# A change to a kernel

A Trainium2 kernel in raw Bass. Each change is traced through the code before it is run; then its result is given, and at the end why.

## The inputs

The reference program's inputs, by name, type and shape:

~~~text
x: float32 [16, 128, 256]
ctx_2048: float32 [16, 128, 256]
mask_BxS2_bk0: bool [16, 128]
L0_xattn_wq: float32 [256, 256]
L0_xattn_bq: float32 [256]
L0_xattn_wkv: float32 [512, 256]
L0_xattn_bkv: float32 [512]
L0_xattn_wp: float32 [256, 256]
L0_xattn_bp: float32 [256]
L0_ffn_attn_norm_w: float32 [256]
L0_ffn_q_w: float32 [2048, 256]
L0_ffn_k_w: float32 [512, 256]
L0_ffn_v_w: float32 [512, 256]
L0_ffn_o_w: float32 [256, 2048]
L0_ffn_q_norm_w: float32 [128]
L0_ffn_k_norm_w: float32 [128]
L0_ffn_ffn_norm_w: float32 [256]
L0_ffn_gate_w: float32 [8, 256]
L0_ffn_wg: float32 [8, 176, 256]
L0_ffn_wu: float32 [8, 176, 256]
L0_ffn_wd: float32 [8, 256, 176]
L1_ffn_w_gate: float32 [1024, 256]
L1_ffn_w_up: float32 [1024, 256]
L1_ffn_w_down: float32 [256, 1024]
L1_ffn_subln_weight: float32 [1024]
L2_xattn_q_w: float32 [256, 256]
L2_xattn_q_b: float32 [256]
L2_xattn_k_w: float32 [256, 256]
L2_xattn_k_b: float32 [256]
L2_xattn_v_w: float32 [256, 256]
L2_xattn_v_b: float32 [256]
L2_xattn_k_img_w: float32 [256, 256]
L2_xattn_k_img_b: float32 [256]
L2_xattn_v_img_w: float32 [256, 256]
L2_xattn_v_img_b: float32 [256]
L2_xattn_o_w: float32 [256, 256]
L2_xattn_o_b: float32 [256]
L2_xattn_norm_q_w: float32 [256]
L2_xattn_norm_k_w: float32 [256]
L2_xattn_norm_k_img_w: float32 [256]
L2_ffn_A: float32 [64, 16, 256]
L2_ffn_B: float32 [64, 256, 16]
L2_ffn_W: float32 [256, 256]
L2_ffn_bias: float32 [256]
L3_xattn_Wq: float32 [256, 256]
L3_xattn_bq: float32 [256]
L3_xattn_Wkv: float32 [256, 512]
L3_xattn_bkv: float32 [512]
L3_xattn_Wp: float32 [256, 256]
L3_xattn_bp: float32 [256]
L3_ffn_gate_w: float32 [8, 256]
L3_ffn_expert_gate: float32 [8, 176, 256]
L3_ffn_expert_up: float32 [8, 176, 256]
L3_ffn_expert_down: float32 [8, 256, 176]
L3_ffn_shared_gate: float32 [352, 256]
L3_ffn_shared_up: float32 [352, 256]
L3_ffn_shared_down: float32 [256, 352]
~~~

## The kernel

This version passes the check below. Parts that the changes do not touch are left out, as marked.

~~~python
from contextlib import ExitStack
import concourse.bass as bass
from concourse import mybir
F32 = mybir.dt.float32
BF16 = mybir.dt.bfloat16
U8 = mybir.dt.uint8
ALU = mybir.AluOpType
ACT = mybir.ActivationFunctionType
X = mybir.AxisListType.X
RMAX = bass.bass_isa.ReduceOp.max
RADD = bass.bass_isa.ReduceOp.add
P = 128
B = 16
D = 256
DC = D // P
NH, HD = 16, 16
GH, GKV, GD = 16, 4, 128
E, I, ISH = 8, 176, 352
EI = E * I
F = 1024
AR, RR = 64, 16
PAIR = 2
NI = B // PAIR
# ... lines 24 to 40 left out
    at = sum(layout[k] for k in names[:names.index(name)])
    return arena[:, at:at + layout[name]]
def semaphores(nc, ctx, phase, names):
    return {k: ctx.enter_context(nc.semaphore(phase + k)) for k in names.split()}
# ... lines 45 to 49 left out
def tiles(eng, t):
    n = [t * PAIR + (j + 1) for j in range(PAIR)]
    return n if isinstance(t, int) else [eng.snap(x) for x in n]
def overlapped(eng, body):
    body(0, None)
    with eng.Fori(1, NI) as i:
        body(i, eng.snap(i - 1))
    body(None, NI - 1)
def halves(eng, front, back):
    def half(t):
        n = tiles(eng, t) if t is not None else None
        def run(stage, *js):
            if t is not None:
                for j in js:
                    stage(j, n, t + 1)
        return run
    return half(front), half(back)
def loads_ahead(sp, load, store, start_next):
    load(0)
    load(1)
    start_next()
    with sp.Fori(2, NI) as i:
        load(i)
        store(sp.snap(i - 2))
    store(NI - 2)
    store(NI - 1)
# ... lines 76 to 78 left out
def credit(nc, k, sems, **first):
    for c, (name, count) in enumerate(first.items()):
        nc.vector.memset(k["scratch"][:, 8 + c:9 + c], 0.0).then_inc(sems[name], count)
def xatt0(nc, k, x_in, x_out, ctx_T, arena, load_next):
    with ExitStack() as ctx:
        def sb(name, shape, dt=F32):
            return ctx.enter_context(nc.sbuf_tensor("xatt0_" + name, shape, dt))
        def w(name):
            return part(arena, W_XATT0, name)
# ... lines 88 to 94 left out
        S = k["psum"][:, 0:4, :].rearrange("p g (c m) -> p g c m", c=4)
        TP = k["psum"][:, 4:6, :].rearrange("p r (c m) -> p r c m", c=4)
        V = k["psum"][:, 4:6, :]
        M = k["psum"][:, 6:8, :]
# ... lines 99 to 103 left out
        xt = sb("xt", [P, PAIR, D])
# ... lines 105 to 107 left out
        sm = sb("sm", [P, PAIR, 8])
        xn = sb("xn", [P, PAIR, D])
        xb = sb("xb", [P, PAIR, D])
        xr = sb("xr", [P, PAIR, D])
        xT = sb("xT", [P, PAIR, DC, P])
# ... lines 113 to 125 left out
            def load(t):
                for j in range(PAIR):
                    sp.wait_ge(s["v"], t * PAIR + 1)
                    sp.wait_ge(s["biased"], t * PAIR + 1)
                    sp.dma_start(ct[:, j], ctx_T[t * PAIR + j]).then_inc(s[f"c_loaded{j}"], 16)
                    sp.dma_start(xt[:, j], x_in[t * PAIR + j]).then_inc(s[f"x_loaded{j}"], 16)
            def store(t):
                m = tiles(sp, t)
                for j in range(PAIR):
                    sp.wait_ge(s["y"], m[j] + 1)
                    sp.dma_start(x_out[t * PAIR + j], y[:, j]).then_inc(s[f"stored{j}"], 16)
# ... lines 137 to 151 left out
                        nc.gpsimd.tensor_tensor(sm[:, j, 1:2], sm[:, j, 0:1], k["neg_half"][:], ALU.pow).then_inc(s["rstd"], 1)
# ... lines 153 to 164 left out
            def turned_x(j, n, t):
                act.wait_ge(s["xT_psum"], n[j])
                nc.scalar.copy(xT[:, j], M[:, j, 0:DC * P]).then_inc(s["xT"], 1)
# ... lines 168 to 177 left out
            def body(front, back):
                f, b = halves(act, front, back)
                for j in range(PAIR):
                    b(exp, j)
                    f(turned_x, j)
                    b(turned_p, j)
                b(turned_o, 0, 1)
# ... lines 185 to 216 left out
                nc.vector.tensor_scalar(sm[:, j, 0:1], mv[:, j, 1:2], 1e-5, None, ALU.add).then_inc(s["var"], 1)
            def quantise(j, n, turn):
                dve.wait_ge(s["rstd"], n[j])
                nc.vector.tensor_scalar(xn[:, j], xt[:, j], mv[:, j, 0:1], sm[:, j, 1:2], ALU.subtract, ALU.mult).then_inc(s["normed"], 1)
# ... lines 221 to 271 left out
            def body(front, back):
                f, b = halves(dve, front, back)
                f(norm, 0, 1)
                b(softmax, 0)
                f(keys, 0)
                f(quantise, 0, 1)
                b(softmax, 1)
                f(keys, 1)
                b(output, 0)
                f(values, 0, 1)
                b(output, 1)
                f(queries, 0, 1)
                b(residual, 0, 1)
            overlapped(dve, body)
        @block.tensor
        def _(pe):
# ... lines 288 to 291 left out
                        last = nc.tensor.transpose(TP[:, m, oc * DC + ic], wi[:, m * DC + oc, ic * P:(ic + 1) * P], k["ident"][:])
            last.then_inc(s["wt_psum"], 1)
            pe.wait_ge(s["wt_done"], 3)
            def keys(j, n, turn):
                pe.wait_ge(s[f"c_loaded{j}"], turn * 16)
                wk = w("wk").rearrange("p (c o) -> p c o", c=DC)
# ... lines 298 to 307 left out
            def turn_x(j, n, turn):
                pe.wait_ge(s["quantised"], n[j])
                pe.wait_ge(s["kT"], n[j])
                for ic in range(DC):
                    last = nc.tensor.transpose(M[:, j, ic * P:(ic + 1) * P], xn[:, j, ic * P:(ic + 1) * P], k["ident"][:])
                last.then_inc(s["xT_psum"], 1)
# ... lines 314 to 338 left out
                        last = nc.tensor.transpose(TP[:, g % 2, c], pr[:, j, g, c], k["ident"][:])
# ... lines 340 to 350 left out
                    last = nc.tensor.transpose(M[:, j, ic * P:(ic + 1) * P], o[:, j, ic * P:(ic + 1) * P], k["ident"][:])
# ... lines 352 to 357 left out
            def body(front, back):
# ... lines 359 to 376 left out
def gqa(nc, k, x_in, hid_out, arena, load_next):
    HQK = GH + GKV
    GROUPS = HQK // 4 + GH // 4
    SEQ = PAIR * GROUPS
    with ExitStack() as ctx:
        def sb(name, shape, dt=F32):
            return ctx.enter_context(nc.sbuf_tensor("gqa_" + name, shape, dt))
        def w(name):
            return part(arena, W_GQA, name)
# ... lines 386 to 391 left out
        TP = k["psum"][:, 4:6, :].rearrange("p r (c m) -> p r c m", c=4)
        M = k["psum"][:, 6:8, :]
# ... lines 394 to 396 left out
        xt = sb("xt", [P, PAIR, D])
        st = sb("st", [P, PAIR, 6])
        mv = sb("mv", [P, PAIR, 2])
        sm = sb("sm", [P, PAIR, 8])
        xn = sb("xn", [P, PAIR, D])
        xr = sb("xr", [P, PAIR, D])
# ... lines 403 to 416 left out
        def _(sp):
            def load(t):
                for j in range(PAIR):
                    sp.wait_ge(s["normed"], t * PAIR + 1)
                    sp.dma_start(xt[:, j], x_in[t * PAIR + j]).then_inc(s[f"x_loaded{j}"], 16)
            def store(t):
                m = tiles(sp, t)
                for j in range(PAIR):
                    sp.wait_ge(s["y"], m[j] + 1)
                    sp.dma_start(hid_out[t * PAIR + j], y[:, j]).then_inc(s[f"stored{j}"], 16)
            start_next, finish_next = load_next
# ... lines 428 to 432 left out
        def _(pool):
# ... lines 434 to 438 left out
            def body(front, back):
# ... lines 440 to 443 left out
                        nc.gpsimd.tensor_tensor(sm[:, j, 1:2], sm[:, j, 0:1], k["neg_half"][:], ALU.pow).then_inc(s["rstd"], 1)
                    for j in range(PAIR):
                        pool.wait_ge(s["ms_eps"], n[j])
                        nc.gpsimd.tensor_tensor(sm[:, j, 5:6], sm[:, j, 4:5], k["neg_half"][:], ALU.pow).then_inc(s["rms"], 1)
                    for j in range(PAIR):
                        pool.wait_ge(s["q_eps"], n[j])
                        nc.gpsimd.tensor_tensor(nq[:, j, 1], nq[:, j, 0], k["neg_half"][:].to_broadcast([P, HQK]), ALU.pow).then_inc(s["q_rms"], 1)
# ... lines 451 to 460 left out
        def _(act):
# ... lines 462 to 494 left out
            def body(front, back):
# ... lines 496 to 519 left out
        def _(dve):
# ... lines 521 to 531 left out
            def norm(j, n, turn):
# ... lines 533 to 537 left out
                nc.vector.tensor_scalar(sm[:, j, 0:1], mv[:, j, 1:2], 1e-5, None, ALU.add).then_inc(s["var"], 1)
# ... lines 539 to 541 left out
                nc.vector.tensor_scalar(xn[:, j], xt[:, j], mv[:, j, 0:1], sm[:, j, 1:2], ALU.subtract, ALU.mult).then_inc(s["normed"], 1)
# ... lines 543 to 550 left out
                nc.vector.scalar_tensor_tensor(h[:, j], xn[:, j], sm[:, j, 5:6], w("norm"), ALU.mult, ALU.mult).then_inc(s["scaled"], 1)
# ... lines 552 to 579 left out
            def residual(j, n, turn):
# ... lines 581 to 584 left out
            def body(front, back):
# ... lines 586 to 603 left out
        def _(pe):
            pe.wait_ge(s["mask_made"], 2)
            wk, wv, wq = (w(m).rearrange("p (c o) -> p c o", c=DC) for m in ("wk", "wv", "wq"))
# ... lines 607 to 610 left out
                    last = nc.tensor.transpose(M[:, j, ic * P:(ic + 1) * P], h[:, j, ic * P:(ic + 1) * P], k["ident"][:])
# ... lines 612 to 638 left out
                        last = nc.tensor.transpose(TP[:, (first + g) % 2, c], buf[:, j, 4 * g + c], k["ident"][:])
# ... lines 640 to 674 left out
            def body(front, back):
# ... lines 676 to 706 left out
def moe(nc, k, layout, x_in, src_in, out, arena, load_next):
# ... lines 708 to 711 left out
    CH = [(c, min(512, G - c)) for c in range(0, G, 512)]
    TG = -(-DN // 4)
    SEQ = PAIR * len(CH)
    with ExitStack() as ctx:
        def sb(name, shape, dt=F32):
            return ctx.enter_context(nc.sbuf_tensor(("moe0_" if first else "moe3_") + name, shape, dt))
        def w(name):
            return part(arena, layout, name)
# ... lines 720 to 725 left out
        TP = k["psum"][:, 4:6, :].rearrange("p r (c m) -> p r c m", c=4)
        M = k["psum"][:, 6:8, :]
        index = sb("index", [P, 2, E])
        xt = sb("xt", [P, PAIR, D])
# ... lines 730 to 732 left out
        sm = sb("sm", [P, PAIR, 12])
# ... lines 734 to 768 left out
                    nc.gpsimd.tensor_tensor(sm[:, j, 1:2], sm[:, j, 0:1], k["neg_half"][:], ALU.pow).then_inc(s["rstd"], 1)
# ... lines 770 to 775 left out
        def _(act):
            with act.Fori(0, NI) as i:
# ... lines 778 to 802 left out
                def store(j):
                    act.wait_ge(s["y"], n[j] + 1)
                    act.dma_start(out[i * PAIR + j], y[:, j]).then_inc(s[f"stored{j}"], 16)
# ... lines 806 to 811 left out
        def _(dve):
# ... lines 813 to 834 left out
                    nc.vector.tensor_scalar(sm[:, j, 0:1], sm[:, j, 2:3], 1e-6, None, ALU.add).then_inc(s["var"], 1)
                else:
                    nc.vector.tensor_scalar(sm[:, j, 0:1], mv[:, j, 1:2], 1e-5, None, ALU.add).then_inc(s["var"], 1)
            def norm(j, n, turn):
                dve.wait_ge(s["rstd"], n[j])
                if first:
                    nc.vector.scalar_tensor_tensor(tok[:, j], ht[:, j], sm[:, j, 1:2], w("norm"), ALU.mult, ALU.mult).then_inc(s["tok"], 1)
# ... lines 842 to 849 left out
            def route(j, n, turn):
# ... lines 851 to 885 left out
            def residual(j, n, turn):
# ... lines 887 to 901 left out
        def _(pe):
# ... lines 903 to 905 left out
            with pe.Fori(0, NI) as i:
# ... lines 907 to 910 left out
                        last = nc.tensor.transpose(M[:, j, ic * P:(ic + 1) * P], ht[:, j, ic * P:(ic + 1) * P], k["ident"][:])
# ... lines 912 to 921 left out
                        last = nc.tensor.transpose(M[:, j, ic * P:(ic + 1) * P], tok[:, j, ic * P:(ic + 1) * P], k["ident"][:])
# ... lines 923 to 943 left out
                            last = nc.tensor.transpose(TP[0:size, q % 2, c % 4], h[:, j, c * P:c * P + size], k["ident"][:])
                        last.then_inc(s["turned"], 1)
                def down(j):
# ... lines 947 to 956 left out
def xmask(nc, k, x_in, x_out, ctx_T, ctx_rows, masks, load_next):
    with ExitStack() as ctx:
        def sb(name, shape, dt=F32):
            return ctx.enter_context(nc.sbuf_tensor("xmask_" + name, shape, dt))
# ... lines 961 to 964 left out
        M = k["psum"][:, 6:8, :]
        xt = sb("xt", [P, PAIR, D])
# ... lines 967 to 973 left out
        sm = sb("sm", [P, PAIR, 8])
        xn = sb("xn", [P, PAIR, D])
        xT = sb("xT", [P, PAIR, DC, P])
# ... lines 977 to 995 left out
                    nc.gpsimd.tensor_tensor(sm[:, j, 1:2], sm[:, j, 0:1], k["neg_half"][:], ALU.pow).then_inc(s["rstd"], 1)
        @block.scalar
        def _(act):
            with act.Fori(0, NI) as i:
# ... lines 1000 to 1003 left out
                def turned_x(j):
                    act.wait_ge(s["xT_psum"], n[j])
                    nc.scalar.copy(xT[:, j], M[:, j, 0:DC * P]).then_inc(s["xT"], 1)
# ... lines 1007 to 1013 left out
                def store(j):
                    act.wait_ge(s["y"], n[j] + 1)
                    act.dma_start(x_out[i * PAIR + j], y[:, j]).then_inc(s[f"stored{j}"], 16)
# ... lines 1017 to 1022 left out
        def _(dve):
            credit(nc, k, s, y=1, stored0=16, stored1=16)
            def norm(j, n, turn):
# ... lines 1026 to 1030 left out
                nc.vector.tensor_scalar(sm[:, j, 0:1], mv[:, j, 1:2], 1e-5, None, ALU.add).then_inc(s["var"], 1)
# ... lines 1032 to 1035 left out
            def scaled(j, n, turn):
                dve.wait_ge(s["rstd"], n[j])
                nc.vector.tensor_scalar(xn[:, j], xt[:, j], mv[:, j, 0:1], sm[:, j, 1:2], ALU.subtract, ALU.mult).then_inc(s["normed"], 1)
# ... lines 1039 to 1047 left out
                nc.vector.tensor_scalar(sm[:, j, 3:4], sm[:, j, 2:3], -(D ** -0.5), None, ALU.mult).then_inc(s["bias"], 1)
# ... lines 1049 to 1054 left out
            def residual(j, n, turn):
# ... lines 1056 to 1065 left out
        def _(pe):
            with pe.Fori(0, NI) as i:
                n, turn = tiles(pe, i), pe.snap(i + 1)
                def turn_x(j):
                    pe.wait_ge(s["normed"], n[j])
                    for ic in range(DC):
                        last = nc.tensor.transpose(M[:, j, ic * P:(ic + 1) * P], xn[:, j, ic * P:(ic + 1) * P], k["ident"][:])
                    last.then_inc(s["xT_psum"], 1)
# ... lines 1074 to 1081 left out
                    nc.tensor.transpose(M[:, j, P:2 * P], pr[:, j], k["ident"][:]).then_inc(s["pT_psum"], 1)
# ... lines 1083 to 1085 left out
                    nc.tensor.matmul(M[:, j, D:2 * D], pT[:, j], cr[:, j], start=True, stop=True).then_inc(s["y_psum"], 1)
# ... lines 1087 to 1091 left out
def bit(nc, k, x_in, x_out, arena, load_next):
    FC = F // P
    HALF = F // 2
    CH = 2
    SEQ = PAIR * CH
    with ExitStack() as ctx:
        def sb(name, shape, dt=F32):
            return ctx.enter_context(nc.sbuf_tensor("bit_" + name, shape, dt))
        def w(name):
            return part(arena, W_BIT, name)
# ... lines 1102 to 1108 left out
        M = k["psum"][:, 6:8, :]
        MB = M.rearrange("p j c -> p (j c)").bitcast(BF16).rearrange("p (j c) -> p j c", j=PAIR)
        TP = k["psum"][:, 4:6, :].rearrange("p j c -> p (j c)").bitcast(BF16).rearrange("p (j c m) -> p j c m", j=PAIR, m=P)
        ws = sb("ws", [P, 6, 3])
        wt = sb("wt", [P, DC * F])
        wb = sb("wb", [P, 3, DC * F], BF16)
        xt = sb("xt", [P, PAIR, D])
        st = sb("st", [P, PAIR, 6])
        mv = sb("mv", [P, PAIR, 2])
        sm = sb("sm", [P, PAIR, 24])
        xn = sb("xn", [P, PAIR, D])
        xq = sb("xq", [P, PAIR, D], BF16)
        xT = sb("xT", [P, PAIR, DC, P], BF16)
# ... lines 1122 to 1144 left out
                    nc.gpsimd.tensor_tensor(sm[:, j, 1:2], sm[:, j, 0:1], k["neg_half"][:], ALU.pow).then_inc(s["rstd"], 1)
# ... lines 1146 to 1150 left out
                    nc.gpsimd.tensor_tensor(sm[:, j, 12:13], sm[:, j, 11:12], k["neg_half"][:], ALU.pow).then_inc(s["rstd2"], 1)
        @block.scalar
        def _(act):
            with act.Fori(0, NI) as i:
                n = tiles(act, i)
                def turned_x(j):
                    act.wait_ge(s["xT_psum"], n[j])
                    nc.scalar.copy(xT[:, j], MB[:, j, 0:DC * P]).then_inc(s["xT"], 1)
# ... lines 1159 to 1166 left out
                def squares(j):
                    act.wait_ge(s["act_g"], n[j])
                    nc.scalar.activation(a[:, j], a[:, j], ACT.Square, accum_out=sm[:, j, 8:9]).then_inc(s["squares"], 1)
# ... lines 1170 to 1172 left out
                def store(j):
                    act.wait_ge(s["y"], n[j] + 1)
                    act.dma_start(x_out[i * PAIR + j], y[:, j]).then_inc(s[f"stored{j}"], 16)
# ... lines 1176 to 1181 left out
        def _(dve):
# ... lines 1183 to 1202 left out
            def norm(j, n, turn):
# ... lines 1204 to 1208 left out
                nc.vector.tensor_scalar(sm[:, j, 0:1], mv[:, j, 1:2], 1e-5, None, ALU.add).then_inc(s["var"], 1)
            def quantise(j, n, turn):
                dve.wait_ge(s["rstd"], n[j])
                nc.vector.tensor_scalar(xn[:, j], xt[:, j], mv[:, j, 0:1], sm[:, j, 1:2], ALU.subtract, ALU.mult).then_inc(s["normed"], 1)
# ... lines 1213 to 1260 left out
            def residual(j, n, turn):
# ... lines 1262 to 1276 left out
        def _(pe):
# ... lines 1278 to 1280 left out
            with pe.Fori(0, NI) as i:
                n = tiles(pe, i)
                def turn_x(j):
                    pe.wait_ge(s["quantised"], n[j])
                    for ic in range(DC):
                        last = nc.tensor.transpose(MB[:, j, ic * P:(ic + 1) * P], xq[:, j, ic * P:(ic + 1) * P], k["ident_b"][:])
                    last.then_inc(s["xT_psum"], 1)
# ... lines 1288 to 1301 left out
                def down(j):
# ... lines 1303 to 1311 left out
def xatt2(nc, k, x_in, x_out, ctx_T, arena, load_next):
    GROUPS = 2 + 4
    SEQ = PAIR * GROUPS
    with ExitStack() as ctx:
        def sb(name, shape, dt=F32):
            return ctx.enter_context(nc.sbuf_tensor("xatt2_" + name, shape, dt))
        def w(name):
            return part(arena, W_XATT2, name)
# ... lines 1320 to 1324 left out
        TP = k["psum"][:, 4:6, :].rearrange("p r (c m) -> p r c m", c=4)
        V = k["psum"][:, 4:6, :]
# ... lines 1327 to 1335 left out
        xn = sb("xn", [P, PAIR, D])
        xb = sb("xb", [P, PAIR, D])
        xr = sb("xr", [P, PAIR, D])
        xT = sb("xT", [P, PAIR, DC, P])
# ... lines 1340 to 1353 left out
        def _(sp):
            def load(t):
                for j in range(PAIR):
                    sp.wait_ge(s["v"], t * PAIR + 1)
                    sp.wait_ge(s["biased"], t * PAIR + 1)
                    sp.dma_start(ct[:, j], ctx_T[t * PAIR + j]).then_inc(s[f"c_loaded{j}"], 16)
                    sp.dma_start(xt[:, j], x_in[t * PAIR + j]).then_inc(s[f"x_loaded{j}"], 16)
            def store(t):
                m = tiles(sp, t)
                for j in range(PAIR):
                    sp.wait_ge(s["y"], m[j] + 1)
                    sp.dma_start(x_out[t * PAIR + j], y[:, j]).then_inc(s[f"stored{j}"], 16)
            start_next, finish_next = load_next
# ... lines 1367 to 1371 left out
        def _(pool):
# ... lines 1373 to 1375 left out
            def body(front, back):
# ... lines 1377 to 1395 left out
        def _(act):
            def turned_x(j, n, turns):
                act.wait_ge(s["xT_psum"], n[j])
                nc.scalar.copy(xT[:, j], M[:, j, 0:DC * P]).then_inc(s["xT"], 1)
            def squares(j, n, turns):
                act.wait_ge(s["qk"], n[j])
                nc.scalar.activation(sq[:, j], qk[:, j], ACT.Square).then_inc(s["squares"], 1)
# ... lines 1403 to 1417 left out
            def body(front, back):
                f, b = halves(act, front, back)
                f(turned_x, 0, 1)
                for j in range(PAIR):
                    b(exp, j)
                    f(squares, j)
                    b(turned_p, j)
                f(turned_qk, 0, 1)
                b(turned_o, 0, 1)
            overlapped(act, body)
        @block.vector
        def _(dve):
            credit(nc, k, s, y=1, v=1, biased=1, kept=2, shifted=1, evacuated=2, stored0=16, stored1=16)
            dve.wait_ge(s["padded"], 1)
            def norm(j, n, turn):
                dve.wait_ge(s[f"x_loaded{j}"], turn * 16)
# ... lines 1434 to 1437 left out
                nc.vector.tensor_scalar(sm[:, j, 0:1], mv[:, j, 1:2], 1e-5, None, ALU.add).then_inc(s["var"], 1)
            def scaled(j, n, turn):
                dve.wait_ge(s["rstd"], n[j])
                nc.vector.tensor_scalar(xn[:, j], xt[:, j], mv[:, j, 0:1], sm[:, j, 1:2], ALU.subtract, ALU.mult).then_inc(s["normed"], 1)
            def bias(j, n, turn):
# ... lines 1443 to 1448 left out
            def sums(j, n, turn):
                dve.wait_ge(s["squares"], n[j])
# ... lines 1451 to 1468 left out
            def output(j, n, turn):
                O = M[:, j, 0:NH * (HD + 1)].rearrange("p (h d) -> p h d", h=NH)
                dve.wait_ge(s["o_psum"], n[j])
                nc.vector.reciprocal(rd[:, j], O[:, :, HD]).then_inc(s["denom"], 1)
                dve.wait_ge(s["denom"], n[j])
                nc.vector.tensor_tensor(o[:, j].rearrange("p (h d) -> p h d", h=NH), O[:, :, 0:HD],
                                        rd[:, j].unsqueeze(2).to_broadcast([P, NH, HD]), ALU.mult).then_inc(s["o_norm"], 1)
            def residual(j, n, turn):
                dve.wait_ge(s["y_psum"], n[j])
                dve.wait_ge(s["kept"], n[j] + 2)
                dve.wait_ge(s[f"stored{j}"], turn * 16)
                nc.vector.tensor_tensor(y[:, j], M[:, j, 0:D], xr[:, j], ALU.add).then_inc(s["y"], 1)
            def body(front, back):
                f, b = halves(dve, front, back)
                f(norm, 0, 1)
                f(scaled, 0, 1)
                for j in range(PAIR):
                    b(softmax, j)
                    f(bias, j)
                f(sums, 0, 1)
                f(rms, 0, 1)
                b(output, 0)
                f(values, 0, 1)
                b(output, 1)
                b(residual, 0, 1)
            overlapped(dve, body)
        @block.tensor
        def _(pe):
            wq, wk, wv, wo = (w(m).rearrange("p (c o) -> p c o", c=DC) for m in ("wq", "wk", "wv", "wo"))
            def turn_x(j, n, turns):
                pe.wait_ge(s["normed"], n[j])
                for ic in range(DC):
                    last = nc.tensor.transpose(M[:, j, ic * P:(ic + 1) * P], xn[:, j, ic * P:(ic + 1) * P], k["ident"][:])
                last.then_inc(s["xT_psum"], 1)
            def queries_keys(j, n, turns):
                pe.wait_ge(s[f"c_loaded{j}"], turns * 16)
                pe.wait_ge(s["xT"], n[j])
                for m, (src, wt) in enumerate(((xT, wq), (ct, wk))):
                    for ic in range(DC):
                        last = nc.tensor.matmul(M[:, j, m * D:(m + 1) * D], src[:, j, ic], wt[:, ic], start=ic == 0, stop=ic == DC - 1)
                last.then_inc(s["qk_psum"], 1)
            def values(j, n, turns):
                for ic in range(DC):
                    last = nc.tensor.matmul(V[:, j, 0:D], ct[:, j, ic], wv[:, ic], start=ic == 0, stop=ic == DC - 1)
                last.then_inc(s["v_psum"], 1)
            def turn(q, turns, blocks):
                pe.wait_ge(s["evacuated"], (turns - 1) * SEQ + (q + 1))
                for c, b in enumerate(blocks):
                    last = nc.tensor.transpose(TP[:, q % 2, c], b, k["ident"][:])
                last.then_inc(s["turned"], 1)
            def turn_qk(j, n, turns):
# ... lines 1520 to 1522 left out
                for g in range(2):
                    turn(2 * j + g, turns, [qkp[:, j, NH * g + 4 * c:NH * g + 4 * c + 4].rearrange("p h d -> p (h d)") for c in range(4)])
            def scores(j, n, turns):
                pe.wait_ge(s["evacuated"], (turns - 1) * SEQ + (2 * j + 4))
# ... lines 1527 to 1532 left out
            def turn_p(j, n, turns):
                pe.wait_ge(s["exped"], n[j])
                for g in range(4):
                    turn(2 * PAIR + 4 * j + g, turns, [pr[:, j, g, c] for c in range(4)])
            def attend(j, n, turns):
                O = M[:, j, 0:NH * (HD + 1)].rearrange("p (h d) -> p h d", h=NH)
                pe.wait_ge(s["v"], n[j] + 1)
                pe.wait_ge(s["evacuated"], (turns - 1) * SEQ + (2 * PAIR + 4 * j + 6))
# ... lines 1541 to 1544 left out
            def turn_o(j, n, turns):
                pe.wait_ge(s["o_norm"], n[j])
                for ic in range(DC):
                    last = nc.tensor.transpose(M[:, j, ic * P:(ic + 1) * P], o[:, j, ic * P:(ic + 1) * P], k["ident"][:])
                last.then_inc(s["oT_psum"], 1)
            def project(j, n, turns):
# ... lines 1551 to 1553 left out
                last.then_inc(s["y_psum"], 1)
            def body(front, back):
                f, b = halves(pe, front, back)
                b(scores, 0)
                if back is not None:
                    pe.wait_ge(s["y"], back * PAIR + 1)
                f(turn_x, 0, 1)
# ... lines 1561 to 1565 left out
                if front is not None:
# ... lines 1567 to 1569 left out
                f(turn_qk, 0, 1)
                b(turn_o, 0, 1)
                b(project, 0, 1)
            overlapped(pe, body)
    end_phase(nc, s)
def arrow(nc, k, x_in, x_out, arena, load_next):
    AC = AR * RR // P
    TOP = 4
    SEQ = PAIR * AC // 4
    with ExitStack() as ctx:
        def sb(name, shape, dt=F32):
            return ctx.enter_context(nc.sbuf_tensor("arrow_" + name, shape, dt))
        def w(name):
            return part(arena, W_ARROW, name)
# ... lines 1584 to 1590 stand in the diff
        index = sb("index", [P, AR])
        count = sb("count", [P, TOP])
        xt = sb("xt", [P, PAIR, D])
        st = sb("st", [P, PAIR, 6])
        mv = sb("mv", [P, PAIR, 2])
# ... lines 1596 to 1604 stand in the diff
        uT = sb("uT", [P, PAIR, AC, P])
        y = sb("y", [P, PAIR, D])
# ... lines 1607 to 1661 stand in the diff
                nc.vector.bn_stats(st[:, j], xt[:, j]).then_inc(s["stats"], 1)
                hold(dve, k["scratch"][:, j:j + 1], s["stats"], n[j])
                nc.vector.bn_aggr(mv[:, j], st[:, j]).then_inc(s["mean"], 1)
                dve.wait_ge(s["mean"], n[j])
                nc.vector.tensor_scalar(sm[:, j, 0:1], mv[:, j, 1:2], 1e-5, None, ALU.add).then_inc(s["var"], 1)
            def scaled(j, n, turn):
                dve.wait_ge(s["rstd"], n[j])
                nc.vector.tensor_scalar(xn[:, j], xt[:, j], mv[:, j, 0:1], sm[:, j, 1:2], ALU.subtract, ALU.mult).then_inc(s["normed"], 1)
            def norms(j, n, turn):
                dve.wait_ge(s["squares"], n[j])
                nc.vector.tensor_reduce(nr[:, j, 0], wk[:, j], X, ALU.add).then_inc(s["norms"], 1)
            def route(j, n, turn):
                norm_, above, tied, sel = (nr[:, j, m] for m in range(1, 5))
                best, best2, pick = t8[:, j, 0], t8[:, j, 1], t8[:, j, 2, 0:TOP]
                hold(dve, k["scratch"][:, 2 + j:3 + j], s["root"], n[j])
# ... lines 1677 to 1681 left out
                nc.vector.max(best2, tied).then_inc(s["top2"], 1)
                dve.wait_ge(s["above"], n[j])
                nc.vector.tensor_scalar(pick, count[:], sm[:, j, 2:3], float(TOP), ALU.add, ALU.is_equal).then_inc(s["pick"], 1)
                dve.wait_ge(s["pick"], n[j])
                dve.wait_ge(s["top2"], n[j])
                nc.vector.tensor_tensor_reduce(pick, pick, best2[:, 0:TOP], 1.0, 0.0, ALU.mult, ALU.add, sm[:, j, 3:4]).then_inc(s["thr"], 1)
                dve.wait_ge(s["thr"], n[j])
                nc.vector.scalar_tensor_tensor(sel, tied, sm[:, j, 3:4], above, ALU.is_ge, ALU.add).then_inc(s["sel"], 1)
                dve.wait_ge(s["sel"], n[j])
                nc.vector.tensor_scalar(nr[:, j, 5], sel, 1.0 / TOP, None, ALU.mult).then_inc(s["route"], 1)
            def combine(j, n, turn):
                dve.wait_ge(s["route"], n[j])
                r = nr[:, j, 5].unsqueeze(2).to_broadcast([P, AR, RR])
                nc.vector.tensor_tensor(wk[:, j], vec[:, j], r, ALU.mult).then_inc(s["routed"], 1)
# ... lines 1696 to 1750 stand in the diff
    with ExitStack() as ctx:
        def sb(name, shape, dt=F32):
            return ctx.enter_context(nc.sbuf_tensor("qkv3_" + name, shape, dt))
        def w(name):
            return part(arena, W_QKV3, name)
        s = semaphores(nc, ctx, "qkv3_", """
            padded weights_next x_loaded0 x_loaded1 c_loaded0 c_loaded1 q_stored0 q_stored1 s_stored0 s_stored1
            k_stored0 k_stored1 v_stored0 v_stored1 stats mean var rstd normed xT_psum xT qk_psum qk amax steps recip
            divided rounded q_step q_copied kq k_hi k_r1 k_mid k_r2 k_lo v_psum v vpos vmax qT_psum qT kT_psum kT""")
        bank = lambda a: k["psum"][:, a:a + 2, :].rearrange("p j c -> p (j c)").bitcast(BF16)
        QP = k["psum"][:, 0:4, :].rearrange("p j c -> p (j c)").bitcast(BF16).rearrange("p (j h m) -> p j h m", j=PAIR, h=NH)
        KP = bank(4).rearrange("p (j h m) -> p j h m", j=PAIR, h=NH // 2)
        M = k["psum"][:, 6:8, :]
# ... lines 1764 to 1769 left out
        xn = sb("xn", [P, PAIR, D])
        xT = sb("xT", [P, PAIR, DC, P])
# ... lines 1772 to 1782 left out
        def _(sp):
            with sp.Fori(0, NI) as i:
                n, turn = tiles(sp, i), sp.snap(i + 1)
                for j in range(PAIR):
                    sp.wait_ge(s["v"], i * PAIR + 1)
                    sp.wait_ge(s["normed"], i * PAIR + 1)
                    sp.dma_start(ct[:, j], ctx_T[i * PAIR + j]).then_inc(s[f"c_loaded{j}"], 16)
                    sp.dma_start(xt[:, j], x_in[i * PAIR + j]).then_inc(s[f"x_loaded{j}"], 16)
# ... lines 1791 to 1799 left out
            for step in load_next:
                step(sp, s["weights_next"])
        @block.gpsimd
        def _(pool):
            nc.gpsimd.memset(Qp[:], 0.0).then_inc(s["padded"], 1)
            with pool.Fori(0, NI) as i:
                n = tiles(pool, i)
                for j in range(PAIR):
                    pool.wait_ge(s["var"], n[j])
                    nc.gpsimd.tensor_tensor(sm[:, j, 1:2], sm[:, j, 0:1], k["neg_half"][:], ALU.pow).then_inc(s["rstd"], 1)
        @block.scalar
        def _(act):
            with act.Fori(0, NI) as i:
                n, turn = tiles(act, i), act.snap(i + 1)
                def turned_x(j):
                    act.wait_ge(s["xT_psum"], n[j])
                    nc.scalar.copy(xT[:, j], M[:, j, 0:DC * P]).then_inc(s["xT"], 1)
                def turned_k(j):
                    act.wait_ge(s["kT_psum"], n[j])
                    act.wait_ge(s[f"k_stored{j}"], turn * 16)
                    nc.scalar.copy(kT[:, j], KP[0:W3, j]).then_inc(s["kT"], 1)
                def turned_q(j):
                    act.wait_ge(s["qT_psum"], n[j])
                    act.wait_ge(s[f"q_stored{j}"], turn * 16)
                    nc.scalar.copy(qT[:, j, 0:NH // 2], QP[0:W3, j, 0:NH // 2])
                    nc.scalar.copy(qT[:, j, NH // 2:], QP[0:W3, j, NH // 2:]).then_inc(s["qT"], 1)
                def store(j):
                    act.wait_ge(s["q_step"], n[j])
                    act.dma_start(step_out[i * PAIR + j], sq[:, j]).then_inc(s[f"s_stored{j}"], 16)
                    act.wait_ge(s["qT"], n[j])
                    act.dma_start(qT_out[i * PAIR + j], qT[:, j].rearrange("p h m -> p (h m)")).then_inc(s[f"q_stored{j}"], 16)
                for stage in (turned_x, turned_q, turned_k, store):
# ... lines 1832 to 1837 left out
        def _(dve):
            credit(nc, k, s, v=1, normed=1, **{f"{m}_stored{j}": 16 for m in "qskv" for j in range(PAIR)})
            nc.vector.memset(vmax[:], 0.0).then_inc(s["vmax"], 1)
            dve.wait_ge(s["padded"], 1)
            def norm(j, n, turn):
                dve.wait_ge(s[f"x_loaded{j}"], turn * 16)
# ... lines 1844 to 1847 left out
                nc.vector.tensor_scalar(sm[:, j, 0:1], mv[:, j, 1:2], 1e-5, None, ALU.add).then_inc(s["var"], 1)
            def scaled(j, n, turn):
                dve.wait_ge(s["rstd"], n[j])
                nc.vector.tensor_scalar(xn[:, j], xt[:, j], mv[:, j, 0:1], sm[:, j, 1:2], ALU.subtract, ALU.mult).then_inc(s["normed"], 1)
            def bias(j, n, turn):
                dve.wait_ge(s["qk_psum"], n[j])
                nc.vector.tensor_tensor(qk[:, j], M[:, j].rearrange("p (h d) -> p h d", d=HD), bqk.rearrange("p (h d) -> p h d", d=HD), ALU.add).then_inc(s["qk"], 1)
            def quantise(j, n, turn):
                amax, step, inv = (stp[:, j, m] for m in range(3))
# ... lines 1857 to 1859 left out
                nc.vector.tensor_scalar(step[:, 0:NH], amax[:, 0:NH], 1.0 / 127.0, 1e-8 * HD ** 0.5, ALU.mult, ALU.max)
                nc.vector.tensor_scalar(step[:, NH:], amax[:, NH:], 1.0 / 127.0, 1e-8, ALU.mult, ALU.max).then_inc(s["steps"], 1)
                dve.wait_ge(s["steps"], n[j])
                nc.vector.reciprocal(inv, step).then_inc(s["recip"], 1)
                dve.wait_ge(s[f"s_stored{j}"], turn * 16)
                nc.vector.tensor_scalar(sq[:, j], step[:, 0:NH], HD ** -0.5, None, ALU.mult).then_inc(s["q_step"], 1)
                dve.wait_ge(s["recip"], n[j])
                nc.vector.tensor_tensor(qk[:, j], qk[:, j], inv.unsqueeze(2).to_broadcast([P, 2 * NH, HD]), ALU.mult).then_inc(s["divided"], 1)
# ... lines 1868 to 1875 left out
            def split_k(j, n, turn):
                rest = r1[:, j]
                kh, km, kl = (Kp[:, j, :, m] for m in range(3))
                nc.vector.tensor_tensor(rest.rearrange("p q (a d) -> p (q a) d", a=2), qk[:, j, NH:], stp[:, j, 1, NH:].unsqueeze(2).to_broadcast([P, NH, HD]), ALU.mult).then_inc(s["kq"], 1)
# ... lines 1880 to 1904 left out
        def _(pe):
            wq, wk, wv = (w(m).rearrange("p (c o) -> p c o", c=DC) for m in ("wq", "wk", "wv"))
            with pe.Fori(0, NI) as i:
                n, turn = tiles(pe, i), pe.snap(i + 1)
                def turn_x(j):
                    pe.wait_ge(s["normed"], n[j] + 1)
                    for ic in range(DC):
                        last = nc.tensor.transpose(M[:, j, ic * P:(ic + 1) * P], xn[:, j, ic * P:(ic + 1) * P], k["ident"][:])
                    last.then_inc(s["xT_psum"], 1)
# ... lines 1914 to 1940 left out
def attend3(nc, k, qT_in, step_in, out, KT, vbuf, vmax, load_next):
# ... lines 1942 to 1948 left out
    with ExitStack() as ctx:
        def sb(name, shape, dt=F32):
            return ctx.enter_context(nc.sbuf_tensor("attend3_" + name, shape, dt))
# ... lines 1952 to 1956 left out
        TP = k["psum"][:, 6, :].bitcast(BF16).rearrange("p (c m) -> p c m", m=P)
        O = k["psum"][:, 7, 0:D]
        va = sb("va", [P, 3, D])
        V = sb("V", [P, B, D], BF16)
# ... lines 1961 to 1974 left out
        def _(sp):
            for step in load_next:
                step(sp, s["weights_next"])
            def load(i, j):
                sp.dma_start(qt[:, j], qT_in[i * PAIR + j]).then_inc(s[f"q_loaded{j}"], 16)
                sp.dma_start(sq[:, j], step_in[i * PAIR + j]).then_inc(s[f"s_loaded{j}"], 16)
            def store(i, j):
                sp.wait_ge(s["o_done"], i * PAIR + (j + 1))
                sp.dma_start(out[i * PAIR + j], o[:, j]).then_inc(s[f"o_stored{j}"], 16)
# ... lines 1984 to 1998 left out
        def _(act):
# ... lines 2000 to 2006 left out
            def turned(i, u):
                act.wait_ge(s["turned"], i * TU + (u + 5))
                nc.scalar.copy(pT[:, u % 4], TP).then_inc(s["evacuated"], 1)
            def body(i, first):
                for u in range(TU):
                    exp(i, u)
                    if u >= 2:
                        turned(i, u - 2)
                    elif not first:
                        turned(i - 1, TU - 2 + u)
# ... lines 2017 to 2022 left out
        def _(dve):
# ... lines 2024 to 2039 left out
            def bias(i, u):
# ... lines 2041 to 2066 left out
            def body(i, first):
# ... lines 2068 to 2088 left out
        def _(pe):
# ... lines 2090 to 2120 left out
            def body(i, first):
                for u in range(TU):
                    score(i, u)
                    if u >= LAG:
                        turn(i, u - LAG)
                    elif not first:
                        turn(i - 1, TU - LAG + u)
                    if u > LAG:
                        attend(i, u - LAG - 1)
                    elif not first:
                        attend(i - 1, TU - LAG - 1 + u)
# ... lines 2132 to 2140 left out
def build(nc, x, ctx_T, out, packs):
# ... lines 2142 to 2146 left out
    with ExitStack() as ctx:
# ... lines 2148 to 2152 left out
        psum = ctx.enter_context(nc.psum_tensor("psum", [P, 8, 512], F32))
        ident = ctx.enter_context(nc.sbuf_tensor("ident", [P, P], F32))
        ident_b = ctx.enter_context(nc.sbuf_tensor("ident_b", [P, P], BF16))
        neg_half = ctx.enter_context(nc.sbuf_tensor("neg_half", [P, 1], F32))
# ... lines 2157 to 2194 left out
def kernel(**inputs):
# ... lines 2196 to 2223 left out
    packs["gqa"] = dict(
        wq=cols(g("L0_ffn_q_w").T), wk=cols(g("L0_ffn_k_w").T), wv=cols(g("L0_ffn_v_w").T), wo=cols(g("L0_ffn_o_w").T),
        norm=row(g("L0_ffn_attn_norm_w")), qn=row(g("L0_ffn_q_norm_w")), kn=row(g("L0_ffn_k_norm_w")),
# ... lines 2227 to 2250 left out
    down = np.zeros((DN3 * P, D), np.float32)
# ... lines 2252 to 2273 left out
~~~

## The check

Each version is built for the chip and then run in the instruction-level simulator with its race detector on. The run must end, and the outputs must be finite and agree with the reference within bounds. A version can fail by a data race, a semaphore race, a deadlock, NaN or inf, wrong values, a read of memory that it has not written, or a refusal by the build. The simulator fills memory that was never written with NaN and refuses most reads of bytes that still belong to an earlier tile.

## Change 1, to the kernel above

~~~diff
--- before.py
+++ after.py
@@ -1584,7 +1584,7 @@
         s = semaphores(nc, ctx, "arrow_", """
             tables weights_next x_loaded0 x_loaded1 stored0 stored1 stats mean var rstd normed biased xT_psum xT
             vecs_psum vecs squares norms root top above tied top2 pick thr sel route routed v outer
-            turned evacuated y_psum y""")
+            turned evacuated linear_psum linear y_psum y""")
         V = k["psum"][:, 0:4, :].rearrange("p (j b) c -> p j (b c)", j=PAIR)
         TP = k["psum"][:, 4:6, :].rearrange("p r (c m) -> p r c m", c=4)
         M = k["psum"][:, 6:8, :]
@@ -1596,9 +1596,11 @@
         sm = sb("sm", [P, PAIR, 4])
         xn = sb("xn", [P, PAIR, D])
         xb = sb("xb", [P, PAIR, D])
+        xr = sb("xr", [P, PAIR, D])
         xT = sb("xT", [P, PAIR, DC, P])
         vec = sb("vec", [P, PAIR, AR, RR])
         wk = sb("wk", [P, PAIR, AR, RR])
+        outer = sb("outer", [P, PAIR, AR, RR])
         nr = sb("nr", [P, PAIR, 6, AR])
         t8 = sb("t8", [P, PAIR, 4, 8])
         vr = sb("vr", [P, PAIR, RR])
@@ -1607,55 +1609,65 @@
         block = ctx.enter_context(nc.Block())
         @block.sync
         def _(sp):
-            with sp.Fori(0, NI) as i:
-                for j in range(PAIR):
-                    sp.wait_ge(s["y"], i * PAIR + 1)
-                    sp.dma_start(xt[:, j], x_in[i * PAIR + j]).then_inc(s[f"x_loaded{j}"], 16)
-            for step in load_next:
-                step(sp, s["weights_next"])
+            def load(t):
+                for j in range(PAIR):
+                    sp.wait_ge(s["normed"], t * PAIR + 1)
+                    sp.wait_ge(s["biased"], t * PAIR + 1)
+                    sp.dma_start(xt[:, j], x_in[t * PAIR + j]).then_inc(s[f"x_loaded{j}"], 16)
+            def store(t):
+                m = tiles(sp, t)
+                for j in range(PAIR):
+                    sp.wait_ge(s["y"], m[j] + 1)
+                    sp.dma_start(x_out[t * PAIR + j], y[:, j]).then_inc(s[f"stored{j}"], 16)
+            start_next, finish_next = load_next
+            loads_ahead(sp, load, store, lambda: start_next(sp, s["weights_next"]))
+            for j in range(PAIR):
+                sp.wait_ge(s[f"stored{j}"], (NI + 1) * 16)
+            finish_next(sp, s["weights_next"])
         @block.gpsimd
         def _(pool):
             nc.gpsimd.iota(index[:], pattern=[[-1, AR]], base=AR, channel_multiplier=0, allow_small_or_imprecise_dtypes=True)
             nc.gpsimd.iota(count[:], pattern=[[1, TOP]], base=1, channel_multiplier=0, allow_small_or_imprecise_dtypes=True).then_inc(s["tables"], 1)
-            with pool.Fori(0, NI) as i:
-                n, turn = tiles(pool, i), pool.snap(i + 1)
-                for j in range(PAIR):
-                    pool.wait_ge(s["var"], n[j])
-                    nc.gpsimd.tensor_tensor(sm[:, j, 1:2], sm[:, j, 0:1], k["neg_half"][:], ALU.pow).then_inc(s["rstd"], 1)
-                for j in range(PAIR):
-                    pool.wait_ge(s[f"x_loaded{j}"], turn * 16)
-                    nc.gpsimd.tensor_tensor(xb[:, j], xt[:, j], w("bias"), ALU.add).then_inc(s["biased"], 1)
+            def body(front, back):
+                if front is not None:
+                    n, turn = tiles(pool, front), front + 1
+                    for j in range(PAIR):
+                        pool.wait_ge(s["var"], n[j])
+                        nc.gpsimd.tensor_tensor(sm[:, j, 1:2], sm[:, j, 0:1], k["neg_half"][:], ALU.pow).then_inc(s["rstd"], 1)
+                    for j in range(PAIR):
+                        pool.wait_ge(s[f"x_loaded{j}"], turn * 16)
+                        if back is not None:
+                            pool.wait_ge(s["linear"], n[j] - 2)
+                        nc.gpsimd.tensor_tensor(xb[:, j], xt[:, j], w("bias"), ALU.add).then_inc(s["biased"], 1)
+            overlapped(pool, body)
         @block.scalar
         def _(act):
-            with act.Fori(0, NI) as i:
-                n = tiles(act, i)
-                def turned_x(j):
-                    act.wait_ge(s["xT_psum"], n[j])
-                    nc.scalar.copy(xT[:, j], M[:, j, 0:DC * P]).then_inc(s["xT"], 1)
-                def squares(j):
-                    act.wait_ge(s["vecs_psum"], n[j])
-                    nc.scalar.copy(vec[:, j], V[:, j].rearrange("p (a r) -> p a r", r=RR)).then_inc(s["vecs"], 1)
-                    act.wait_ge(s["vecs"], n[j] + 1)
-                    nc.scalar.activation(wk[:, j], vec[:, j], ACT.Square).then_inc(s["squares"], 1)
-                def root(j):
-                    act.wait_ge(s["norms"], n[j])
-                    nc.scalar.activation(nr[:, j, 1], nr[:, j, 0], ACT.Sqrt).then_inc(s["root"], 1)
-                def turned_u(j):
-                    for g in range(AC // 4):
-                        q = j * (AC // 4) + g
-                        act.wait_ge(s["turned"], i * SEQ + (q + 1))
-                        nc.scalar.copy(uT[:, j, 4 * g:4 * g + 4], TP[:, q % 2]).then_inc(s["evacuated"], 1)
-                def store(j):
-                    act.wait_ge(s["y"], n[j] + 1)
-                    act.dma_start(x_out[i * PAIR + j], y[:, j]).then_inc(s[f"stored{j}"], 16)
-                for stage in (turned_x, squares, root, turned_u, store):
-                    for j in range(PAIR):
-                        stage(j)
-            for j in range(PAIR):
-                act.wait_ge(s[f"stored{j}"], (NI + 1) * 16)
+            def turned_x(j, n, turns):
+                act.wait_ge(s["xT_psum"], n[j])
+                nc.scalar.copy(xT[:, j], M[:, j, 0:DC * P]).then_inc(s["xT"], 1)
+            def squares(j, n, turns):
+                act.wait_ge(s["vecs_psum"], n[j])
+                nc.scalar.copy(vec[:, j], V[:, j].rearrange("p (a r) -> p a r", r=RR)).then_inc(s["vecs"], 1)
+                act.wait_ge(s["vecs"], n[j] + 1)
+                nc.scalar.activation(wk[:, j], vec[:, j], ACT.Square).then_inc(s["squares"], 1)
+            def root(j, n, turns):
+                act.wait_ge(s["norms"], n[j])
+                nc.scalar.activation(nr[:, j, 1], nr[:, j, 0], ACT.Sqrt).then_inc(s["root"], 1)
+            def turned_u(j, n, turns):
+                for g in range(AC // 4):
+                    q = j * (AC // 4) + g
+                    act.wait_ge(s["turned"], (turns - 1) * SEQ + (q + 1))
+                    nc.scalar.copy(uT[:, j, 4 * g:4 * g + 4], TP[:, q % 2]).then_inc(s["evacuated"], 1)
+            def body(front, back):
+                f, b = halves(act, front, back)
+                f(turned_x, 0, 1)
+                f(squares, 0, 1)
+                b(turned_u, 0, 1)
+                f(root, 0, 1)
+            overlapped(act, body)
         @block.vector
         def _(dve):
-            credit(nc, k, s, y=1, vecs=1, evacuated=2, stored0=16, stored1=16)
+            credit(nc, k, s, y=1, normed=1, biased=1, vecs=1, evacuated=2, stored0=16, stored1=16)
             dve.wait_ge(s["tables"], 1)
             def norm(j, n, turn):
                 dve.wait_ge(s[f"x_loaded{j}"], turn * 16)
@@ -1696,55 +1708,74 @@
                 dve.wait_ge(s["routed"], n[j])
                 nc.vector.tensor_reduce(vr[:, j], wk[:, j].rearrange("p a r -> p r a"), X, ALU.add).then_inc(s["v"], 1)
                 dve.wait_ge(s["v"], n[j])
-                nc.vector.tensor_tensor(wk[:, j], vr[:, j].unsqueeze(1).to_broadcast([P, AR, RR]), r, ALU.mult).then_inc(s["outer"], 1)
+                nc.vector.tensor_tensor(outer[:, j], vr[:, j].unsqueeze(1).to_broadcast([P, AR, RR]), r, ALU.mult).then_inc(s["outer"], 1)
             def residual(j, n, turn):
                 dve.wait_ge(s["y_psum"], n[j])
-                dve.wait_ge(s["biased"], n[j])
                 dve.wait_ge(s[f"stored{j}"], turn * 16)
-                nc.vector.tensor_tensor(y[:, j], M[:, j, 0:D], xb[:, j], ALU.add).then_inc(s["y"], 1)
-            with dve.Fori(0, NI) as i:
-                n, turn = tiles(dve, i), dve.snap(i + 1)
-                for stage in (norm, scaled, norms, route, combine, residual):
-                    for j in range(PAIR):
-                        stage(j, n, turn)
+                nc.vector.tensor_tensor(y[:, j], M[:, j, 0:D], xr[:, j], ALU.add).then_inc(s["y"], 1)
+            def linear(j, n, turn):
+                dve.wait_ge(s["linear_psum"], n[j])
+                dve.wait_ge(s["biased"], n[j] + 1)
+                nc.vector.tensor_tensor(xr[:, j], V[:, j, 0:D], xb[:, j], ALU.add).then_inc(s["linear"], 1)
+            def body(front, back):
+                f, b = halves(dve, front, back)
+                f(norm, 0, 1)
+                f(scaled, 0, 1)
+                f(norms, 0, 1)
+                f(route, 0, 1)
+                b(residual, 0, 1)
+                f(combine, 0, 1)
+                f(linear, 0, 1)
+            overlapped(dve, body)
         @block.tensor
         def _(pe):
             a, wt = (w(m).rearrange("p (c o) -> p c o", c=DC) for m in ("a", "w"))
-            b = w("b").rearrange("p (c o) -> p c o", c=AC)
-            with pe.Fori(0, NI) as i:
-                n = tiles(pe, i)
-                def turn_x(j):
-                    pe.wait_ge(s["normed"], n[j])
+            down = w("b").rearrange("p (c o) -> p c o", c=AC)
+            def turn_x(j, n, turns):
+                pe.wait_ge(s["normed"], n[j] + 1)
+                for ic in range(DC):
+                    last = nc.tensor.transpose(M[:, j, ic * P:(ic + 1) * P], xn[:, j, ic * P:(ic + 1) * P], k["ident"][:])
+                last.then_inc(s["xT_psum"], 1)
+            def vectors(j, n, turns):
+                pe.wait_ge(s["xT"], n[j])
+                pe.wait_ge(s["vecs"], (turns - 1) * PAIR + 1)
+                for c in range(2):
                     for ic in range(DC):
-                        last = nc.tensor.transpose(M[:, j, ic * P:(ic + 1) * P], xn[:, j, ic * P:(ic + 1) * P], k["ident"][:])
-                    last.then_inc(s["xT_psum"], 1)
-                def vectors(j):
-                    pe.wait_ge(s["xT"], n[j])
-                    pe.wait_ge(s["vecs"], i * PAIR + 1)
-                    for c in range(2):
-                        for ic in range(DC):
-                            last = nc.tensor.matmul(V[:, j, c * 512:(c + 1) * 512], xT[:, j, ic], a[:, ic, c * 512:(c + 1) * 512], start=ic == 0, stop=ic == DC - 1)
-                    last.then_inc(s["vecs_psum"], 1)
-                def turn_u(j):
-                    pe.wait_ge(s["outer"], n[j])
-                    for g in range(AC // 4):
-                        q = j * (AC // 4) + g
-                        pe.wait_ge(s["evacuated"], i * SEQ + (q + 1))
-                        for c in range(4):
-                            at = (4 * g + c) * P // RR
-                            last = nc.tensor.transpose(TP[:, q % 2, c], wk[:, j, at:at + P // RR].rearrange("p a r -> p (a r)"), k["ident"][:])
-                        last.then_inc(s["turned"], 1)
-                def output(j):
-                    for ic in range(DC):
-                        nc.tensor.matmul(M[:, j, 0:D], xT[:, j, ic], wt[:, ic], start=ic == 0, stop=False)
-                    pe.wait_ge(s["evacuated"], i * SEQ + ((j + 1) * (AC // 4) + 2))
-                    for c in range(AC):
-                        last = nc.tensor.matmul(M[:, j, 0:D], uT[:, j, c], b[:, c], start=False, stop=c == AC - 1)
-                    last.then_inc(s["y_psum"], 1)
-                pe.wait_ge(s["y"], i * PAIR + 1)
-                for stage in (turn_x, vectors, turn_u, output):
-                    for j in range(PAIR):
-                        stage(j)
+                        last = nc.tensor.matmul(V[:, j, c * 512:(c + 1) * 512], xT[:, j, ic], a[:, ic, c * 512:(c + 1) * 512], start=ic == 0, stop=ic == DC - 1)
+                last.then_inc(s["vecs_psum"], 1)
+            def turn_u(j, n, turns):
+                pe.wait_ge(s["outer"], n[j])
+                for g in range(AC // 4):
+                    q = j * (AC // 4) + g
+                    pe.wait_ge(s["evacuated"], (turns - 1) * SEQ + (q + 1))
+                    for c in range(4):
+                        at = (4 * g + c) * P // RR
+                        last = nc.tensor.transpose(TP[:, q % 2, c], outer[:, j, at:at + P // RR].rearrange("p a r -> p (a r)"), k["ident"][:])
+                    last.then_inc(s["turned"], 1)
+            def output(j, n, turns):
+                pe.wait_ge(s["evacuated"], (turns - 1) * SEQ + ((j + 1) * (AC // 4) + 2))
+                for c in range(AC):
+                    last = nc.tensor.matmul(M[:, j, 0:D], uT[:, j, c], down[:, c], start=c == 0, stop=c == AC - 1)
+                last.then_inc(s["y_psum"], 1)
+            def linear(j, n, turns):
+                pe.wait_ge(s["vecs"], n[j] + 1)
+                for ic in range(DC):
+                    last = nc.tensor.matmul(V[:, j, 0:D], xT[:, j, ic], wt[:, ic], start=ic == 0, stop=ic == DC - 1)
+                last.then_inc(s["linear_psum"], 1)
+            def body(front, back):
+                f, b = halves(pe, front, back)
+                if back is not None:
+                    pe.wait_ge(s["y"], back * PAIR + 1)
+                f(turn_x, 0, 1)
+                if back is not None and front is not None:
+                    pe.wait_ge(s["linear"], front * PAIR)
+                f(vectors, 0, 1)
+                b(turn_u, 0, 1)
+                if front is not None:
+                    pe.wait_ge(s["xT"], (front + 1) * PAIR)
+                b(output, 0, 1)
+                f(linear, 0, 1)
+            overlapped(pe, body)
     end_phase(nc, s)
 def qkv3(nc, k, x_in, ctx_T, qT_out, step_out, KT, vbuf, vmax, arena, load_next):
     W3 = 3 * 32
~~~

### Trace

1. Hunks in order.
- Semaphores: adds `linear_psum`, `linear`.
- Buffers: adds `xr` (2 KiB per partition) and `outer` (2×64×16×4 = 8 KiB).
- SP: `load` waits on `normed` and `biased`; `store` moves here from ACT; `loads_ahead` drives both.
- Pool: `overlapped`, front half only; the `xb` write waits `linear >= n[j] - 2`.
- ACT: order `turned_x`, `squares`, back `turned_u`, `root`; the store and final `stored` waits leave.
- DVE: credits `normed=1, biased=1`; `combine` writes `outer`; `residual` reads `xr`; new `linear` reads `V[:, j, 0:D]`.
- PE: `turn_x` waits `n[j] + 1`; `turn_u` reads `outer`; `output` loses the `wt` matmuls; new `linear` writes `V[:, j, 0:D]`; new body waits.

Constants: NI = 8, AC = 8, SEQ = 4, n = [2t+1, 2t+2]. V[j] is banks 2j and 2j+1, TP banks 4 and 5, M[j] bank 6+j.

2. `xt` reload. With credit 1, `normed` and `biased` read 2t+1 once both tiles of pair t−1 are done. load(0) needs 1, load(1) needs 3, load(7) needs 15. The readers of `xt` are `bn_stats`, `scaled` and the Pool add. `bn_stats` is ordered before `scaled` through stats, mean, var and rstd. All three readers are covered.

3. Shifted counts. `turn_x` waits `normed >= n[j]+1`: 2 and 3 for t=0. DVE `linear` waits `biased >= n[j]+1`, likewise shifted. `linear` has no credit: after pair t it reads 2t+2. Pool for t=1 waits 1 and 2, the reads of `xb[:, 0]` and `xb[:, 1]` of pair 0. PE waits `front * PAIR` = 2 for front 1 and 14 for front 7. The counts agree. `y`, `stored`, `evacuated` and `vecs` keep their credits; `(turns - 1) * SEQ` equals the old `i * SEQ`.

4. Deadlock, body(1, 0). PE: `y >= 1` by credit; `turn_x(1)` needs `scaled(1)`, which DVE issues after `linear(0)`, itself fed by PE `linear(0)` at the end of the previous body. `vectors(1)` feeds ACT `squares(1)`. `turn_u(0)` needs `outer` from `combine(0)`, earlier on DVE, and `evacuated` from `turned_u(0)`, next on ACT. DVE `norms(1)` feeds ACT `root(1)`, then `route(1)`, then `residual(0)` needs `output(0)`, which needs only `evacuated` and `xT >= 4`. No cycle forms. SP: load(2) needs the Pool adds of pair 1, which need `linear(0)`; store(0) follows. `residual(1)` needs `stored >= 32`, store(0), which sits after load(2), and load(2) needs `scaled(1)` and the Pool adds of pair 1, both earlier. `residual(7)` needs 128, from store(6); the final wait 144 = 16 + 8×16. Every wait is reachable.

5. Banks 6 and 7. `turn_x(f)` writes M after `y >= back*2+1`, which means both `residual(back−1)` reads are complete. `output(back)` writes M after `xT >= (front+1)*2`, both `turned_x(front)` copies complete. In the last body, output(7) follows body(7, 6) and its wait `y >= 7*2+1 = 15` covers `residual(6)`. In body(0, None) M is first written in this phase. `output` now opens with `start=c == 0`, so the group clears its own bits.

6. Banks 0 to 3. PE `linear(f, j)` writes bank 2j after `vecs >= n[j]+1`, the completed ACT copy of V[j]. DVE reads bank 2j after `linear_psum >= n[j]`, while PE may write bank 2 for j=1, a different bank. `vectors(f+1)` waits `linear >= (f+1)*2`, both DVE reads. The ACT copy of V[j] for f+1 follows `vecs_psum`. One PSUM input per DVE instruction, output 256 columns within one bank. Closed by `pe.wait_ge(s["linear"], front * PAIR)`.

7. `xT`. Does `turned_x(f+1)` overwrite it under PE `linear(f)`? It waits `xT_psum`, raised by the completion of the `turn_x(f+1)` transposes, issued after `linear(f)`. The Trainium skill, PSUM page, states that matmuls start and complete in program order. The read is finished.

8. `vec` and `wk`. ACT `squares(f+1)` overwrites `vec[:, j]` and `wk[:, j]`, last read by DVE `combine(f)`. The old order ran through `y`. Now ACT waits `vecs_psum`, from `vectors(f+1)`, which waited `linear >= 2f+2`, raised by DVE `linear(f)`, issued after `combine(f)`. Is `combine(f)` complete then? Inside `combine`, the read of `vec` is waited on by `routed`, and the reduce over `wk` by `v`, both on DVE before `linear(f)` issues. So both reads are complete by semaphore, not by queue order alone. The `wk` write in `combine` follows `norms` through root and route.

9. `outer`. First written in `combine(0)`, read by `turn_u(0)` after `outer >= n[j]`. `combine(f)` overwrites after `residual(f−1)` waited `y_psum` for both j, raised by `output(f−1)`, issued after `turn_u(f−1)` on PE. `uT` is rewritten by `turned_u(b)` after `turned`, from transposes later than `output(b−1)`. TP rotation is unchanged.

10. `xr`. Written by DVE `linear(f)`, read by `residual(f)` one body later. `residual` has no wait on `linear`. The Trainium skill, VectorE page, warns that a same-engine read after write is unsafe without a semaphore. A chain exists: PE waits `linear >= (f+1)*2` in body(f+1, f) before `output(f)`, whose `y_psum` `residual(f)` waits on. That holds for f = 0 to 6.

11. The last pair, f = 7. In PE body(None, 7) the wait is skipped, since `front is None`; the largest `linear` wait on PE is 14, pair 6. PE waits `y >= 15`, `outer >= 15, 16`, `evacuated`. `outer` and `y` come from `combine(7)` and `residual(6)`, both issued before `linear(7)`. On DVE, body(None, 7) runs `residual(7, 0)` straight after `linear(7, 1)`, with waits on `y_psum` and `stored` only. Pool waits `linear` at most 14. No engine ever waits for `linear >= 15` or 16 before `xr[:, 0]` and `xr[:, 1]` are read. One instruction lies between each write and its read, which the VectorE page reports as removing staleness on the chip, but no semaphore orders the pair. The passing code waits after each dependent DVE write (`mean`, `routed`, `v`), and on `kept` before `xr` in `xatt2`. The read of `xr` for pair 7 is an unordered read after write.

12. Write after read on `xr`. `linear(f)` overwrites after `residual(f−1)`, with `combine(f)` between; its waits on `route`, `routed` and `v` concern later DVE instructions of an in-order queue. This is the weaker suspicion. `nr[:, j, 5]`, read by the `outer` multiply, is rewritten in `route(f+1)`, which follows `root(f+1)` and so `turned_u(f)`, downstream of `outer`. `xn` and `sm` are rewritten after chains through `linear_psum` and `normed`.

13. Build. `front + 1`, `n[j] - 2` and `back * PAIR + 1` are forms used by `halves` and `xatt2`. Growth is 10 KiB; the total cannot be formed, as the arena lines are left out. Values: y = (x·w + xb) + u·b, the same sum regrouped.

14. Weighing. No deadlock, bank conflict or unwritten read was found. The one gap is step 11: DVE `residual(7)` reads `xr` written by DVE `linear(7)` with no semaphore between, present on every schedule, at the last pair. Values would likely come out right in simulation, so the outcome turns on the race detector, which should report the pair. The forecast is a data race on `xr`.

Verdict before the run: it fails with a data race (chance of passing: 27 in 100).

### Result

The version failed with a data race.

~~~text
RaceCondition: Single-core race (core 0)
READ(arrow_xr) without proper synchronization with prior op WRITE(arrow_xr) which is DVE instruction #2756, but this READ is only synchronized with DVE instructions through #2755.
Prior Instruction I-4657 : DVE TensorTensor wait:S[arrow_biased]>=R[DVE_tmp_4576] out=[dt.float32@arrow_xr_set:[[512, 128], [1, 256]]] in=[dt.float32@psum_set:[[4096, 128], [1, 256]], dt.float32@arrow_xb_set:[[512, 128], [1, 256]]] op=AluOpType.add  update:S[arrow_linear]++1
Current Instruction I-4667 : DVE TensorTensor wait:S[arrow_stored0]>=128 out=[dt.float32@arrow_y_set:[[512, 128], [1, 256]]] in=[dt.float32@psum_set+3072:[[4096, 128], [1, 256]], dt.float32@arrow_xr_set:[[512, 128], [1, 256]]] op=AluOpType.add  update:S[arrow_y]++1
~~~

## Trying a fix

Step 11 found it. DVE #2756, I-4657, is `linear(7)` for j=0 writing `arrow_xr`; I-4667 is `residual(7)` for j=0, with `stored0` at 128. Coverage through #2755 comes from `outer`. `residual` must itself wait for `linear` at `n[j]`, for both tiles.

~~~diff
--- before.py
+++ after.py
@@ -1713,4 +1713,5 @@
                 dve.wait_ge(s["y_psum"], n[j])
                 dve.wait_ge(s[f"stored{j}"], turn * 16)
+                dve.wait_ge(s["linear"], n[j])
                 nc.vector.tensor_tensor(y[:, j], M[:, j, 0:D], xr[:, j], ALU.add).then_inc(s["y"], 1)
             def linear(j, n, turn):
~~~

`linear` has no credit, so `n[j]` counts the write of the same tile; the last waits are 15 and 16. Both increments are issued earlier on DVE, so no deadlock arises, and no space is added. The message tracks DVE progress as one count, so the waits on `v` in `combine` should also cover the overwrite of `xr` from step 12. A hidden fault after the last pair is the remaining risk, and it looks small. Chance of passing: 92 in 100.

The patched version passed the check.

The pass confirms that the `linear` wait was the missing order, and it agrees with the reading that the semaphore waits on `routed` and `v` in `combine` cover the `xr` overwrite for the detector; it does not show the chip's behaviour, as the patched version was not run on one. The patch cures the fault: the write's own increment now orders the read. For pairs 0 to 6 it repeats order that PE already gave. It gives up no part of the change.

## Why change 1 failed

A read after write on DVE needs a semaphore chain or an explicit drain; queue order does not count. That queue order does not count comes from the message. Before the change, `residual` read `xb` behind its `biased` wait.

The Trainium skill, "VectorE: DVE Perf Modes", reports that one intervening DVE op removed stale reads, as stands here, though AWS's compiler also requires a semaphore; likely only the checker objects (not run on a chip).

The trace in hindsight. Step 11 decided it, building on step 10. Step 12 is false on one point: `route(f)` is issued before `residual(f−1)` in the DVE body, so the `route` wait concerns an earlier instruction. Only the `routed` and `v` waits concern later ones.

The patched version leaves the step 12 suspicion untouched, `linear(f)` overwriting `xr` after `residual(f−1)`, and the checker accepts it; this settles nothing about the chip. Step 13 could not form the space total from the printed lines; the build accepted it. Its claim that `n[j] - 2` is a form used by `halves` or `xatt2` has no printed line behind it. Step 11's aside on `kept` in `xatt2` rested on a writer that is left out.

To carry over. When a loop becomes a software pipeline with a prologue and an epilogue, check every new buffer whose write and read are ordered only through another engine's conditional wait. Run the last body by hand and compare the highest value waited for with the count that the last write raises.
